# First version of a fused two-layer graph network kernel (degree-normalised aggregation, then conv/message/GRU block) in raw Bass with a token-based semaphore scheduler

A Trainium2 kernel in raw Bass, reviewed for correctness before it was run.

## The reference

~~~python
import numpy as np
import jax
import jax.numpy as jnp
def _softmax(x, axis=-1):
    return jax.nn.softmax(x, axis=axis)
def _gelu(x):
    return jax.nn.gelu(x, approximate=True)
def _silu(x):
    return jax.nn.silu(x)
def _sigmoid(x):
    return jax.nn.sigmoid(x)
def _layernorm(x, axis=-1, eps=1e-5):
    m = jnp.mean(x, axis=axis, keepdims=True)
    v = jnp.var(x, axis=axis, keepdims=True)
    return (x - m) / jnp.sqrt(v + eps)
def _scatter_add(tgt, idx, src, axis=0):
    return tgt.at[idx].add(src)
def _segment_sum(src, seg, n):
    return jax.ops.segment_sum(src, seg, n)
kernel_name = 'mk_adj_preln_d2_adj_256_422be1'
def setup_inputs(seed: int = 0):
    np.random.seed(seed)
    _w = jnp.asarray
    def _rec_inputs():
        import jax
        import jax.numpy as jnp
        _gk = jax.random.key(seed)
        x = -0.0002928 + 1 * jax.random.normal(jax.random.fold_in(_gk, 1), (64, 256, 256), jnp.float32)
        _a = jax.random.bernoulli(jax.random.fold_in(_gk, 2), 0.03125, (64, 256, 256))
        _a = jnp.logical_or(_a, jnp.swapaxes(_a, -1, -2))
        _a = jnp.logical_or(_a, jnp.eye(256, dtype=bool))
        _af = _a.astype(jnp.float32)
        _af = _af * jax.random.uniform(jax.random.fold_in(_gk, 3), (64, 256, 256), jnp.float32, 0.05, 1)
        adj = _af
        return x, adj
    x, adj = _rec_inputs()
    def _L0_gnn_setup():
        import jax, jax.numpy as jnp
        import numpy as np
        B, N, DIN, DOUT = (16, 1024, 256, 256)
        key = jax.random.key(seed)
        k1, k2, k3, k4 = jax.random.split(key, 4)
        x = jax.random.normal(k1, (B, N, DIN), dtype=jnp.float32)
        adj = jax.random.uniform(k2, (B, N, N), dtype=jnp.float32)
        W = jax.random.normal(k3, (DOUT, DIN), dtype=jnp.float32) * (1.0 / np.sqrt(DIN))
        b = jax.random.normal(k4, (DOUT,), dtype=jnp.float32) * 0.01
        return {'x': x, 'adj': adj, 'W': W, 'b': b}
    _L0_gnn_all = _L0_gnn_setup()
    _L0_gnn_in = {k: v for k, v in _L0_gnn_all.items() if k in ('W', 'b', )}
    del _L0_gnn_all
    def _L1_gnn_setup():
        import jax, jax.numpy as jnp
        import numpy as np
        from jax import lax
        DIM = 256
        EPS = 1e-05
        def _bn(h, g, b, m, v):
            scale = g / jnp.sqrt(v + EPS)
            return h * scale[None, :, None] + (b - m * scale)[None, :, None]
        def _conv1d(h, w, pad):
            return lax.conv_general_dilated(h, w, window_strides=(1,), padding=[(pad, pad)], dimension_numbers=('NCH', 'OIH', 'NCH'))
        key = jax.random.key(seed)
        ks = jax.random.split(key, 16)
        bs, n, d = (16, 2048, DIM)
        s = 0.05
        return {'x': jax.random.normal(ks[0], (bs, n, d), jnp.float32), 'mask': jnp.ones((bs, n, n), jnp.float32), 'w_se': jax.random.normal(ks[1], (3, d), jnp.float32) * s, 'b_se': jnp.zeros((3,), jnp.float32), 'conv1_w': jax.random.normal(ks[2], (d, d, 1), jnp.float32) * s, 'bn1_g': jnp.ones((d,), jnp.float32), 'bn1_b': jnp.zeros((d,), jnp.float32), 'bn1_m': jnp.zeros((d,), jnp.float32), 'bn1_v': jnp.ones((d,), jnp.float32), 'conv2_w': jax.random.normal(ks[3], (d, d, 17), jnp.float32) * s, 'bn2_g': jnp.ones((d,), jnp.float32), 'bn2_b': jnp.zeros((d,), jnp.float32), 'bn2_m': jnp.zeros((d,), jnp.float32), 'bn2_v': jnp.ones((d,), jnp.float32), 'w_msg': jax.random.normal(ks[4], (d, d), jnp.float32) * s, 'b_msg': jnp.zeros((d,), jnp.float32), 'w_ih': jax.random.normal(ks[5], (3 * d, 2 * d), jnp.float32) * s, 'b_ih': jnp.zeros((3 * d,), jnp.float32), 'w_hh': jax.random.normal(ks[6], (3 * d, d), jnp.float32) * s, 'b_hh': jnp.zeros((3 * d,), jnp.float32)}
    _L1_gnn_all = _L1_gnn_setup()
    _L1_gnn_in = {k: v for k, v in _L1_gnn_all.items() if k in ('w_se', 'b_se', 'conv1_w', 'bn1_g', 'bn1_b', 'bn1_m', 'bn1_v', 'conv2_w', 'bn2_g', 'bn2_b', 'bn2_m', 'bn2_v', 'w_msg', 'b_msg', 'w_ih', 'b_ih', 'w_hh', 'b_hh', )}
    del _L1_gnn_all
    return {
        "x": x,
        "adj": adj,
        "L0_gnn_W": _L0_gnn_in["W"],
        "L0_gnn_b": _L0_gnn_in["b"],
        "L1_gnn_w_se": _L1_gnn_in["w_se"],
        "L1_gnn_b_se": _L1_gnn_in["b_se"],
        "L1_gnn_conv1_w": _L1_gnn_in["conv1_w"],
        "L1_gnn_bn1_g": _L1_gnn_in["bn1_g"],
        "L1_gnn_bn1_b": _L1_gnn_in["bn1_b"],
        "L1_gnn_bn1_m": _L1_gnn_in["bn1_m"],
        "L1_gnn_bn1_v": _L1_gnn_in["bn1_v"],
        "L1_gnn_conv2_w": _L1_gnn_in["conv2_w"],
        "L1_gnn_bn2_g": _L1_gnn_in["bn2_g"],
        "L1_gnn_bn2_b": _L1_gnn_in["bn2_b"],
        "L1_gnn_bn2_m": _L1_gnn_in["bn2_m"],
        "L1_gnn_bn2_v": _L1_gnn_in["bn2_v"],
        "L1_gnn_w_msg": _L1_gnn_in["w_msg"],
        "L1_gnn_b_msg": _L1_gnn_in["b_msg"],
        "L1_gnn_w_ih": _L1_gnn_in["w_ih"],
        "L1_gnn_b_ih": _L1_gnn_in["b_ih"],
        "L1_gnn_w_hh": _L1_gnn_in["w_hh"],
        "L1_gnn_b_hh": _L1_gnn_in["b_hh"],
    }
def reference(x, adj, L0_gnn_W, L0_gnn_b, L1_gnn_w_se, L1_gnn_b_se, L1_gnn_conv1_w, L1_gnn_bn1_g, L1_gnn_bn1_b, L1_gnn_bn1_m, L1_gnn_bn1_v, L1_gnn_conv2_w, L1_gnn_bn2_g, L1_gnn_bn2_b, L1_gnn_bn2_m, L1_gnn_bn2_v, L1_gnn_w_msg, L1_gnn_b_msg, L1_gnn_w_ih, L1_gnn_b_ih, L1_gnn_w_hh, L1_gnn_b_hh):
    import jax
    import jax.numpy as jnp
    def _L0_gnn_ref(x, adj, W, b):
        import jax, jax.numpy as jnp
        import numpy as np
        B, N, DIN, DOUT = (16, 1024, 256, 256)
        n = adj.shape[-1]
        adj_hat = adj + jnp.eye(n, dtype=adj.dtype)
        deg = jnp.sum(adj_hat, axis=-1)
        d_inv_sqrt = jnp.where(deg > 0, deg ** (-0.5), 0.0)
        norm_adj = d_inv_sqrt[:, :, None] * adj_hat * d_inv_sqrt[:, None, :]
        agg = jnp.einsum('bnm,bmf->bnf', norm_adj, x)
        out = jnp.einsum('bnf,of->bno', agg, W) + b
        return jax.nn.relu(out)
    def _L1_gnn_ref(x, mask, w_se, b_se, conv1_w, bn1_g, bn1_b, bn1_m, bn1_v, conv2_w, bn2_g, bn2_b, bn2_m, bn2_v, w_msg, b_msg, w_ih, b_ih, w_hh, b_hh):
        import jax, jax.numpy as jnp
        import numpy as np
        from jax import lax
        DIM = 256
        EPS = 1e-05
        def _bn(h, g, b, m, v):
            scale = g / jnp.sqrt(v + EPS)
            return h * scale[None, :, None] + (b - m * scale)[None, :, None]
        def _conv1d(h, w, pad):
            return lax.conv_general_dilated(h, w, window_strides=(1,), padding=[(pad, pad)], dimension_numbers=('NCH', 'OIH', 'NCH'))
        d = x.shape[-1]
        xc = jnp.transpose(x, (0, 2, 1))
        h = _bn(_conv1d(xc, conv1_w, 0), bn1_g, bn1_b, bn1_m, bn1_v)
        h = jax.nn.relu(h)
        h = _bn(_conv1d(h, conv2_w, 8), bn2_g, bn2_b, bn2_m, bn2_v)
        x_conv = jnp.transpose(jax.nn.relu(h + xc), (0, 2, 1))
        s = x @ w_se.T + b_se
        sq = jnp.sum(s * s, axis=-1)
        dist = sq[:, :, None] + sq[:, None, :] - 2.0 * jnp.einsum('bnd,bmd->bnm', s, s)
        A = jnp.exp(-dist) * mask
        msg = jax.nn.relu(x @ w_msg.T + b_msg)
        x_nmp = jnp.einsum('bnm,bmd->bnd', A, msg)
        x_in = jnp.concatenate([x_conv, x_nmp], axis=-1)
        gi = x_in @ w_ih.T + b_ih
        gh = x @ w_hh.T + b_hh
        gi_r, gi_z, gi_n = (gi[..., :d], gi[..., d:2 * d], gi[..., 2 * d:])
        gh_r, gh_z, gh_n = (gh[..., :d], gh[..., d:2 * d], gh[..., 2 * d:])
        r = jax.nn.sigmoid(gi_r + gh_r)
        z = jax.nn.sigmoid(gi_z + gh_z)
        nn_ = jnp.tanh(gi_n + r * gh_n)
        return (1.0 - z) * nn_ + z * x
    h = jnp.maximum(_layernorm(x, axis=-1), 0.0)
    x = x + _L0_gnn_ref(h, adj, L0_gnn_W, L0_gnn_b)
    h = jnp.maximum(_layernorm(x, axis=-1), 0.0)
    x = x + _L1_gnn_ref(h, adj, L1_gnn_w_se, L1_gnn_b_se, L1_gnn_conv1_w, L1_gnn_bn1_g, L1_gnn_bn1_b, L1_gnn_bn1_m, L1_gnn_bn1_v, L1_gnn_conv2_w, L1_gnn_bn2_g, L1_gnn_bn2_b, L1_gnn_bn2_m, L1_gnn_bn2_v, L1_gnn_w_msg, L1_gnn_b_msg, L1_gnn_w_ih, L1_gnn_b_ih, L1_gnn_w_hh, L1_gnn_b_hh)
    return x
_drawn_inputs = setup_inputs
def setup_inputs(seed=0):
    import zlib
    import numpy as np
    out = dict(_drawn_inputs(seed))
    spreads = {'L1_gnn_b_se': (0.0, 0.8),
     'L1_gnn_bn1_g': (1.0, 0.2),
     'L1_gnn_bn1_b': (0.0, 0.1),
     'L1_gnn_bn1_m': (0.0, 0.1),
     'L1_gnn_bn1_v': (1.0, 0.6),
     'L1_gnn_bn2_g': (1.0, 0.2),
     'L1_gnn_bn2_b': (0.0, 0.512),
     'L1_gnn_bn2_m': (0.0, 0.408),
     'L1_gnn_bn2_v': (1.0, 0.6),
     'L1_gnn_b_msg': (0.0, 0.1),
     'L1_gnn_b_ih': (0.0, 0.31),
     'L1_gnn_b_hh': (0.0, 0.404)}
    factors = {'L0_gnn_b': 8.0}
    for name, (base, spread) in spreads.items():
        noise = np.random.default_rng([zlib.crc32(name.encode()), seed]).standard_normal(out[name].shape)
        drawn = base * np.exp(spread * noise) if base else spread * noise
        out[name] = jnp.asarray(drawn.astype(out[name].dtype))
    for name, factor in factors.items():
        out[name] = (out[name] * factor).astype(out[name].dtype)
    return out
~~~

## The kernel

A first version; none has passed the check yet.

The kernel runs both pre-norm layers for 64 graphs on one core. Part one does layer 0, the second norm, conv1, the message and distance kernel and the neighbour sum as a software pipeline over graphs. Part two does the 17-tap convolution as a 32-point DFT overlap-save, followed by the GRU gates. Most large products use a three-term float32r hi/lo split, and the frequency-domain conv weights are built on VectorE in the gaps of part one. A small `Queues` class records each operation per engine and turns named tokens into semaphore waits, with ring buffers reused through keys such as `("agg", b - 2)`.

~~~python
from contextlib import ExitStack
import numpy as np
import concourse.bass as bass
from concourse import mybir
F32 = mybir.dt.float32
F32R = mybir.dt.float32r
ACT = mybir.ActivationFunctionType
ALU = mybir.AluOpType
AX_X = mybir.AxisListType.X
NT = 32
EPS = 1e-5
TINY = 1e-30
def dft_table():
    f = np.zeros((128, 10, 32))
    t = np.arange(128)[:, None]
    s = t - 16 * np.arange(-1, 9)[None, :] + 8
    inside = (s >= 0) & (s < NT)
    for r in range(32):
        k = r if r < 16 else (16 if r == 16 else r - 16)
        v = np.cos(2 * np.pi * k * s / NT) if r <= 16 else -np.sin(2 * np.pi * k * s / NT)
        f[:, :, r] = np.where(inside, v, 0.0)
    return np.ascontiguousarray(f.reshape(128, 320).astype(np.float32))
def idft_table():
    g = np.zeros((4, 32, 4, 16))
    s = np.arange(16) + 8
    for r in range(32):
        k = r if r < 16 else (16 if r == 16 else r - 16)
        v = np.cos(2 * np.pi * k * s / NT) if r <= 16 else -np.sin(2 * np.pi * k * s / NT)
        v = v * ((1.0 if k in (0, 16) else 2.0) / NT)
        for q in range(4):
            g[q, r, q, :] = v
    return np.ascontiguousarray(g.reshape(128, 64).astype(np.float32))
class Queues:
    def __init__(self, nc, ctx):
        self.nc, self.ctx = nc, ctx
        self.q = {e: [] for e in ("sync", "scalar", "vector", "gpsimd", "tensor")}
        self.sems, self.count = {}, {}
        self.seen = {e: {} for e in self.q}
    def wait(self, eng, after):
        for name, v in after:
            if self.seen[eng].get(name, 0) < v:
                self.seen[eng][name] = v
                self.q[eng].append(lambda e, s=self.sems[name], v=v: e.wait_ge(s, v))
    def op(self, eng, name, build, after=(), inc=1):
        self.wait(eng, after)
        if name is None:
            self.q[eng].append(build)
            return None
        if name not in self.sems:
            self.sems[name] = self.ctx.enter_context(self.nc.semaphore(name.replace(".", "_")))
            self.count[name] = 0
        self.count[name] += inc
        self.q[eng].append(lambda e, s=self.sems[name]: build(e).then_inc(s, inc))
        return name, self.count[name]
    def run(self, eng, e):
        for build in self.q[eng]:
            build(e)
def gnn_kernel(nc, x, adj, w0t, w1mt, wset, wgt, w2r, bc, cols, ftab, gtab, eye, out):
    NB = x.shape[0]
    NP, NG = NB // 2, NB // 4
    x_v = x.rearrange("b (t p) c -> b p t c", p=128)
    adj_v = adj.rearrange("b (t p) m -> b p t m", p=128)
    out_v = out.rearrange("b (t p) c -> b p t c", p=128)
    x2_d = nc.dram_tensor("x2_d", (NB, 128, 512), F32, kind="Internal").ap()
    h1_d = nc.dram_tensor("h1_d", (NB, 128, 512), F32, kind="Internal").ap()
    xn_d = nc.dram_tensor("xn_d", (NP, 128, 2, 2, 256), F32, kind="Internal").ap()
    nm_d = nc.dram_tensor("nm_d", (NP, 2, 128, 2, 2, 256), F32, kind="Internal").ap()
    with ExitStack() as ctx:
        Q = Queues(nc, ctx)
        op = Q.op
        def sb(scope, name, shape, dt=F32):
            return scope.enter_context(nc.sbuf_tensor(name, shape, dt))
        P = [ctx.enter_context(nc.psum_tensor(f"P{i}", [128, 512], F32)) for i in range(8)]
        held = [[] for _ in P]
        turn = [0]
        def bank():
            k = turn[0] % 8
            turn[0] += 1
            return k, held[k]
        def mm3(lhs, rhs, o, first, last, pairs):
            steps = [(l, r) for l, r in pairs]
            n = 3 * len(steps)
            i = 0
            for l, r in steps:
                for a, c in ((0, 0), (0, 1), (1, 0)):
                    yield (lhs[a][l], rhs[c][r], o, first and i == 0, last and i == n - 1)
                    i += 1
        def products(name, steps, after):
            Q.wait("tensor", after)
            steps = list(steps)
            for i, (l, r, o, start, stop) in enumerate(steps):
                done = op("tensor", name if i == len(steps) - 1 else None,
                          lambda e, l=l, r=r, o=o, start=start, stop=stop:
                          e.matmul(o, l, r, start=start, stop=stop, skip_group_check=True))
            return done
        def turns(name, steps, after):
            Q.wait("tensor", after)
            for i, (o, a) in enumerate(steps):
                done = op("tensor", name if i == len(steps) - 1 else None,
                          lambda e, o=o, a=a: e.transpose(o, a, ident[:, :]))
            return done
        def act(name, o, i, func, after, bias=0.0, scale=1.0):
            return op("scalar", name, lambda e: e.activation(o, i, func, bias=bias, scale=scale), after)
        def copy(name, o, i, after):
            return op("scalar", name, lambda e: e.copy(o, i), after)
        def tt(name, o, a, b, alu, after, eng="vector"):
            return op(eng, name, lambda e: e.tensor_tensor(o, a, b, alu), after)
        def ts(name, o, a, s1, s2, op0, op1, after, eng="vector"):
            if op1 is None:
                return op(eng, name, lambda e: e.tensor_scalar(o, a, s1, None, op0), after)
            return op(eng, name, lambda e: e.tensor_scalar(o, a, s1, s2, op0, op1), after)
        def stt(name, o, a, s, b, op0, op1, after):
            return op("vector", name, lambda e: e.scalar_tensor_tensor(
                out=o, in0=a, scalar=s, in1=b, op0=op0, op1=op1), after)
        def load(name, o, i, after=()):
            return op("sync", name, lambda e: e.dma_start(o, i), after, inc=16)
        ident = sb(ctx, "ident", [128, 128])
        col = sb(ctx, "col", [128, 24])
        cold = sb(ctx, "cold", [128, 24])
        wf = sb(ctx, "wf", [128, 32, 2, 256])
        t_ident = load("ld.ident", ident[:, :], eye[:, 0:128])
        t_col = load("ld.col", col[:, 0:21], cols)
        p1 = ExitStack()
        w0 = [sb(p1, f"w0{h}", [128, 2, 256], F32R) for h in "hl"]
        w1m = [sb(p1, f"w1m{h}", [128, 2, 512], F32R) for h in "hl"]
        wse = [sb(p1, f"wse{h}", [128, 2, 128], F32R) for h in "hl"]
        b0 = sb(p1, "b0", [128, 256])
        b1m = sb(p1, "b1m", [128, 512])
        s2 = sb(p1, "s2", [128, 256])
        eye2 = sb(p1, "eye2", [128, 512])
        t_eye2 = load("ld.eye2", eye2[:, :], eye)
        half4 = sb(p1, "half4", [128, 4])
        eo1 = sb(p1, "eo1", [128, 512])
        tab = [sb(p1, f"tab{i}", [128, 512]) for i in range(2)]
        stage = ExitStack()
        st_w0 = sb(stage, "st_w0", [128, 2, 256])
        st_w1 = sb(stage, "st_w1", [128, 2, 512])
        st_se = sb(stage, "st_se", [128, 2, 128])
        half = sb(stage, "half", [128, 256])
        st_bc = sb(stage, "st_bc", [128, 8, 256])
        tl_bc = load("ld.bc", st_bc[:, :, :], bc)
        tl_w0 = load("ld.w0", st_w0[:, :, :], w0t.rearrange("(k p) n -> p k n", p=128))
        tl_w1 = load("ld.w1", st_w1[:, :, :], w1mt.rearrange("(k p) n -> p k n", p=128))
        tl_se = load("ld.se", st_se[:, :, :], wset.rearrange("(k p) n -> p k n", p=128))
        def rsqrt(name, o, a, after):
            h = half4 if a.shape[-1] <= 4 else half
            return tt(name, o, a, h[:, 0:a.shape[-1]], ALU.pow, [t_half] + after, eng="gpsimd")
        def split(tag, hi, lo, full, after):
            th = copy(f"{tag}.hi", hi, full, after)
            tl = tt(f"{tag}.lo", lo, full, hi, ALU.subtract, [th])
            return th, tl
        L0B, G1, B1, M1, V1, G2, V2, MB = range(8)
        _, t_w0 = split("w0", w0[0][:, :, :], w0[1][:, :, :], st_w0[:, :, :], [tl_w0])
        _, t_wse = split("wse", wse[0][:, :, :], wse[1][:, :, :], st_se[:, :, :], [tl_se])
        t_b0 = ts("b0", b0[:, :], st_bc[:, L0B, :], 0.0, None, ALU.add, None, [tl_bc])
        op("gpsimd", None, lambda e: e.memset(half4[:, :], -0.5))
        t_half = op("gpsimd", "half", lambda e: e.memset(half[:, :], -0.5))
        t = ts("bn1.v", st_bc[:, V1, :], st_bc[:, V1, :], EPS, None, ALU.add, None, [tl_bc])
        t = rsqrt("bn1.rs", st_bc[:, V1, :], st_bc[:, V1, :], [t])
        t_s1 = tt("bn1.s", st_bc[:, V1, :], st_bc[:, V1, :], st_bc[:, G1, :], ALU.mult, [t])
        t = tt("bn1.m", st_bc[:, M1, :], st_bc[:, M1, :], st_bc[:, V1, :], ALU.mult, [t_s1])
        t = tt("bn1.b", b1m[:, 0:256], st_bc[:, B1, :], st_bc[:, M1, :], ALU.subtract, [t])
        t_b1m = ts("bmsg", b1m[:, 256:512], st_bc[:, MB, :], 0.0, None, ALU.add, None, [tl_bc])
        t = ts("bn2.v", s2[:, :], st_bc[:, V2, :], EPS, None, ALU.add, None, [tl_bc])
        t = rsqrt("bn2.rs", s2[:, :], s2[:, :], [t])
        t_s2 = tt("bn2.s", s2[:, :], s2[:, :], st_bc[:, G2, :], ALU.mult, [t])
        for k in range(2):
            t = tt("w1.s", st_w1[:, k, 0:256], st_w1[:, k, 0:256], st_bc[:, V1, :], ALU.mult, [t_s1, tl_w1])
        _, t_w1m = split("w1m", w1m[0][:, :, :], w1m[1][:, :, :], st_w1[:, :, :], [t])
        t = ts("c.v", cold[:, 0:2], col[:, 6:8], EPS, None, ALU.add, None, [t_col])
        t = rsqrt("c.rs", cold[:, 0:2], cold[:, 0:2], [t])
        t = tt("c.s", cold[:, 2:4], cold[:, 0:2], col[:, 0:2], ALU.mult, [t])
        t = tt("c.m", cold[:, 4:6], cold[:, 2:4], col[:, 4:6], ALU.mult, [t])
        t_b2 = tt("c.b", cold[:, 6:8], col[:, 2:4], cold[:, 4:6], ALU.subtract, [t])
        t = tt("c.rz", cold[:, 8:12], col[:, 8:12], col[:, 14:18], ALU.add, [t_col])
        t = ts("c.hrz", cold[:, 12:16], cold[:, 8:12], 0.5, None, ALU.mult, None, [t])
        t = ts("c.hn", cold[:, 16:18], col[:, 18:20], 0.5, None, ALU.mult, None, [t_col])
        t_cold = ts("c.se2", cold[:, 18:19], col[:, 20:21], 2.0, None, ALU.mult, None, [t_col])
        bse, bse2 = col[:, 20:21], cold[:, 18:19]
        stage_done = [t_w0, t_wse, t_b0, t_b1m, t_s2, t_w1m]
        stage.close()
        raw = sb(p1, "raw", [128, 17, 2, 256])
        t_raw = load("ld.raw", raw[:, :, :, :], w2r, stage_done)
        r2 = raw[:, :, :, :].rearrange("p k c o -> p k (c o)")
        wf2 = wf[:, :, :, :].rearrange("p f c o -> p f (c o)")
        def freq_weights():
            t = None
            for k in range(17):
                for c in range(2):
                    t = tt("f.w", raw[:, k, c, :], raw[:, k, c, :], s2[:, :], ALU.mult, [t_raw, t_s2])
                    yield
            even, odd = {0: r2[:, 8, :]}, {}
            for j in range(1, 9):
                odd[j] = eo1[:, :] if j == 1 else r2[:, 9 - j, :]
                t1 = tt("f.o", odd[j], r2[:, 8 + j, :], r2[:, 8 - j, :], ALU.subtract, [t])
                t = tt("f.e", r2[:, 8 + j, :], r2[:, 8 + j, :], r2[:, 8 - j, :], ALU.add, [t1])
                even[j] = r2[:, 8 + j, :]
                yield
                yield
            for f in range(9):
                for fun, src, lo_f in ((np.cos, even, 0), (np.sin, odd, 1)):
                    if f < lo_f:
                        continue
                    parts = []
                    for par in range(2):
                        terms = [(src[j], float(fun(2 * np.pi * f * j / NT)))
                                 for j in range(9) if j % 2 == par and j in src]
                        if f in (0, 8):
                            terms = [(s, round(c)) for s, c in terms]
                        terms = [(s, float(c)) for s, c in terms if c != 0.0]
                        parts.append(terms)
                    both = f not in (8,)
                    if fun is np.cos:
                        lo_slot, hi_slot = f, 16 - f
                    else:
                        lo_slot, hi_slot = 16 + f, 32 - f
                    if not both:
                        dst = [wf2[:, lo_slot, :]]
                        terms = parts[0] + parts[1]
                        t = ts("f.t", dst[0], terms[0][0], terms[0][1], None, ALU.mult, None, [t])
                        yield
                        for s, c in terms[1:]:
                            t = stt("f.t", dst[0], s, c, dst[0], ALU.mult, ALU.add, [t])
                            yield
                        continue
                    for par in range(2):
                        d = tab[par][:, :]
                        s, c = parts[par][0] if parts[par] else (None, None)
                        t = ts("f.t", d, s, c, None, ALU.mult, None, [t])
                        yield
                        for s, c in parts[par][1:]:
                            t = stt("f.t", d, s, c, d, ALU.mult, ALU.add, [t])
                            yield
                    t1 = tt("f.t", wf2[:, lo_slot, :], tab[0][:, :], tab[1][:, :], ALU.add, [t])
                    yield
                    if fun is np.cos:
                        t = tt("f.t", wf2[:, hi_slot, :], tab[0][:, :], tab[1][:, :], ALU.subtract, [t1])
                    else:
                        t = tt("f.t", wf2[:, hi_slot, :], tab[1][:, :], tab[0][:, :], ALU.subtract, [t1])
                    yield
        weights = freq_weights()
        xs = [sb(p1, f"xs{i}", [128, 2, 256]) for i in range(3)]
        as_ = [sb(p1, f"as{i}", [128, 2, 256]) for i in range(2)]
        hd = sb(p1, "hd", [128, 2, 256])
        hdx = [[sb(p1, f"hd{h}{i}", [128, 2, 256], F32R) for h in "hl"] for i in range(2)]
        at = [sb(p1, f"at{i}", [128, 512]) for i in range(3)]
        ah = sb(p1, "ah", [128, 512])
        aj = [[sb(p1, f"aj{h}{i}", [128, 512], F32R) for h in "hl"] for i in range(1)]
        ag = [[sb(p1, f"ag{h}{i}", [128, 512], F32R) for h in "hl"] for i in range(1)]
        x2 = [sb(p1, f"x2{i}", [128, 2, 256]) for i in range(2)]
        xn = sb(p1, "xn", [128, 2, 256])
        xt = [sb(p1, f"xt{i}", [128, 512]) for i in range(2)]
        xx = [[sb(p1, f"xx{h}{i}", [128, 512], F32R) for h in "hl"] for i in range(2)]
        tcm = sb(p1, "tcm", [128, 2, 512])
        h1 = [sb(p1, f"h1{i}", [128, 2, 256]) for i in range(1)]
        ms = [[sb(p1, f"ms{h}{i}", [128, 2, 256], F32R) for h in "hl"] for i in range(2)]
        uu = [sb(p1, f"uu{i}", [128, 256]) for i in range(2)]
        vv = [sb(p1, f"vv{i}", [128, 256]) for i in range(2)]
        af = sb(p1, "af", [128, 512])
        ax = [[sb(p1, f"ax{h}{i}", [128, 512], F32R) for h in "hl"] for i in range(1)]
        nm = [[sb(p1, f"nm{h}{i}", [128, 512], F32R) for h in "hl"] for i in range(1)]
        sm = [sb(p1, f"sm{i}", [128, 64]) for i in range(2)]
        for i in range(2):
            op("vector", None, lambda e, i=i: e.memset(uu[i][32:64, :], -1.0))
            t_ones = op("vector", "ones", lambda e, i=i: e.memset(vv[i][64:96, :], -1.0))
        T = {}
        def tk(*keys):
            return [T[k] for k in keys if k in T and T[k] is not None]
        def loads(b):
            s = b % 3
            T["x", b] = load(f"ld.x{s}", xs[s][:, :, :], x_v[b], tk(("x2", b - 3)))
            T["a", b] = load(f"ld.a{b % 2}", as_[b % 2][:, :, :], adj_v[b], tk(("ajt", b - 2), ("deg", b - 2)))
        def norm(tag, b, src, base, after, smt):
            st = smt[:, base:base + 12].rearrange("p (t s) -> p t s", t=2)
            mv = smt[:, base + 12:base + 16].rearrange("p (t s) -> p t s", t=2)
            for i in range(2):
                t = op("vector", f"{tag}.st", lambda e, i=i: e.bn_stats(st[:, i, :], src[:, i, :]), after)
            for i in range(2):
                t2 = op("vector", f"{tag}.ag", lambda e, i=i: e.bn_aggr(mv[:, i, :], st[:, i, :]), [t])
            t3 = ts(f"{tag}.v", smt[:, base + 16:base + 18], mv[:, :, 1], EPS, None, ALU.add, None, [t2])
            return mv[:, :, 0], t3
        def prep(b):
            s, z, smt = b % 3, b % 2, sm[b % 2]
            mean, t_v = norm("n0", b, xs[s], 0, tk(("x", b), ("hd", b - 2), ("xn", b - 2), ("u", b - 2)), smt)
            deg, dd = smt[:, 18:20], smt[:, 22:24]
            rs, dp = smt[:, 28:30], smt[:, 30:32]
            sd, sbias = smt[:, 24:26], smt[:, 26:28]
            t = op("vector", "deg", lambda e: e.tensor_reduce(smt[:, 20:22], as_[b % 2][:, :, :], AX_X, ALU.add),
                   tk(("a", b)))
            T["deg", b] = t
            t_d = ts("degm", deg, smt[:, 20:22], 1.0, TINY, ALU.add, ALU.max, [t])
            t = rsqrt("rs0", smt[:, 28:32], smt[:, 16:20], [t_v, t_d])
            t = stt("dd", dd, smt[:, 20:22], -1.0, dp, ALU.is_gt, ALU.mult, [t])
            t = tt("sd", sd, rs, dd, ALU.mult, [t])
            t = stt("sbias", sbias, mean, -1.0, sd, ALU.mult, ALU.mult, [t])
            for i in range(2):
                T["hd", b] = act("hd", hd[:, i, :], xs[s][:, i, :], ACT.Relu, [t] + tk(("hdlo", b - 1)),
                                 bias=sbias[:, i:i + 1], scale=sd[:, i:i + 1])
            T["hdhi", b] = copy("hdhi", hdx[z][0][:, :, :], hd[:, :, :], tk(("hd", b), ("agg", b - 2)))
            T["hdlo", b] = tt("hdlo", hdx[z][1][:, :, :], hd[:, :, :], hdx[z][0][:, :, :], ALU.subtract,
                              tk(("hdhi", b), ("agg", b - 2)), eng="gpsimd")
        def halves(tag, b, pair, k, after, wait):
            T[tag + "hi", b] = copy(tag + "hi", pair[0], P[k][:, :], [after] + wait)
            T[tag + "lo", b] = tt(tag + "lo", pair[1], P[k][:, :], pair[0], ALU.subtract,
                                  tk((tag + "hi", b)) + wait)
            held[k] = [T[tag + "lo", b]]
        def adj_turn(b):
            s = b % 3
            k, free = bank()
            T["ajt", b] = turns("ajt", [(P[k][:, m * 256 + n * 128:m * 256 + n * 128 + 128],
                                         as_[b % 2][:, n, m * 128:m * 128 + 128])
                                        for m in range(2) for n in range(2)], free + tk(("a", b)) + [t_ident])
            T["raw", b] = copy("raw", at[s][:, :], P[k][:, :], tk(("ajt", b), ("am", b - 3)))
            T["ah", b] = tt("ah", ah[:, :], P[k][:, :], eye2[:, :], ALU.add, tk(("raw", b), ("ajlo", b - 1)) + [t_eye2])
            held[k] = tk(("ah", b))
            T["ajhi", b] = copy("ajhi", aj[0][0][:, :], ah[:, :], tk(("ah", b), ("agg", b - 1)))
            T["ajlo", b] = tt("ajlo", aj[0][1][:, :], ah[:, :], aj[0][0][:, :], ALU.subtract,
                              tk(("ajhi", b), ("agg", b - 1)))
        def agg(b):
            z = b % 2
            k, free = bank()
            steps = []
            for f in range(2):
                steps += mm3([{m: h[:, m, f * 128:f * 128 + 128] for m in range(2)} for h in hdx[z]],
                             [{m: h[:, m * 256:m * 256 + 256] for m in range(2)} for h in aj[0]],
                             P[k][:, f * 256:f * 256 + 256], True, True, [(0, 0), (1, 1)])
            T["agg", b] = products("agg", steps, free + tk(("hdlo", b), ("hdhi", b), ("ajlo", b)))
            halves("ag", b, [h[:, :] for h in ag[0]], k, T["agg", b], tk(("out0", b - 1)))
        def out0(b):
            s, z, smt = b % 3, b % 2, sm[b % 2]
            k, free = bank()
            steps = []
            for n in range(2):
                steps += mm3([{f: h[:, f * 256 + n * 128:f * 256 + n * 128 + 128] for f in range(2)} for h in ag[0]],
                             [{f: h[:, f, :] for f in range(2)} for h in w0],
                             P[k][:, n * 256:n * 256 + 256], True, True, [(0, 0), (1, 1)])
            t_o = T["out0", b] = products("out0", steps, free + tk(("aglo", b)) + [t_w0])
            dd = smt[:, 22:24]
            for n in range(2):
                t = stt("u", x2[z][:, n, :], P[k][:, n * 256:n * 256 + 256], dd[:, n:n + 1], b0[:, :],
                        ALU.mult, ALU.add, [t_o, t_b0] + tk(("sx2", b - 2), ("xn", b - 2)))
            T["u", b] = t
            held[k] = [t]
            T["x2", b] = stt("x2", x2[z][:, :, :], x2[z][:, :, :], 0.0, xs[s][:, :, :], ALU.max, ALU.add, [t])
            T["sx2", b] = load(f"st.x2{z}", x2_d[b], x2[z][:, :, :].rearrange("p t c -> p (t c)"), tk(("x2", b)))
            mean, t_v = norm("n1", b, x2[z], 32, tk(("x2", b)), smt)
            rs, bias = smt[:, 52:54], smt[:, 50:52]
            t = rsqrt("rs1", rs, smt[:, 48:50], [t_v])
            t = stt("n1.b", bias, mean, -1.0, rs, ALU.mult, ALU.mult, [t])
            for i in range(2):
                T["xn", b] = act("xn", xn[:, i, :], x2[z][:, i, :], ACT.Relu, [t] + tk(("xnt", b - 1)),
                                 bias=bias[:, i:i + 1], scale=rs[:, i:i + 1])
        def xn_turn(b):
            z = b % 2
            k, free = bank()
            t = T["xnt", b] = turns("xnt", [(P[k][:, c * 256 + i * 128:c * 256 + i * 128 + 128],
                                             xn[:, i, c * 128:c * 128 + 128])
                                            for c in range(2) for i in range(2)], free + tk(("xn", b)))
            T["xt", b] = copy("xt", xt[z][:, :], P[k][:, :], [t] + tk(("sxt", b - 2), ("xxlo", b - 2)))
            held[k] = [T["xt", b]]
            T["xxhi", b] = copy("xxhi", xx[z][0][:, :], xt[z][:, :], tk(("xt", b), ("cm", b - 2), ("s", b - 2)))
            T["xxlo", b] = tt("xxlo", xx[z][1][:, :], xt[z][:, :], xx[z][0][:, :], ALU.subtract,
                              tk(("xxhi", b), ("cm", b - 2), ("s", b - 2)))
            T["sxt", b] = load(f"st.xt{z}", xn_d[b // 2][:, :, b % 2, :],
                               xt[z][:, :].rearrange("p (c t) -> p c t", c=2), tk(("xt", b)))
        def conv1_msg(b):
            z = b % 2
            for i in range(2):
                k, free = bank()
                steps = mm3([{c: h[:, c * 256 + i * 128:c * 256 + i * 128 + 128] for c in range(2)} for h in xx[z]],
                            [{c: h[:, c, :] for c in range(2)} for h in w1m],
                            P[k][:, :], True, True, [(0, 0), (1, 1)])
                T["cm", b] = products("cm", steps, free + tk(("xxlo", b)) + [t_w1m])
                t = tt("tcm", tcm[:, i, :], P[k][:, :], b1m[:, :], ALU.add,
                       tk(("cm", b), ("h1", b - 1), ("mslo", b - 1)) + [t_b1m])
                held[k] = [t]
            T["tcm", b] = t
            k, free = bank()
            steps = mm3([{c: h[:, c, :] for c in range(2)} for h in wse],
                        [{c: h[:, c * 256:c * 256 + 256] for c in range(2)} for h in xx[z]],
                        P[k][:, 0:256], True, True, [(0, 0), (1, 1)])
            t = T["s", b] = products("s", steps, free + [t_wse])
            wait = [t, t_col, t_cold, t_ones] + tk(("dist", b - 2))
            act(None, vv[z][0:32, :], P[k][0:32, 0:256], ACT.Identity, wait, bias=bse[0:32, :])
            act(None, uu[z][0:32, :], P[k][0:32, 0:256], ACT.Identity, wait, bias=bse2[0:32, :], scale=2.0)
            act(None, vv[z][32:64, :], P[k][32:64, 0:256], ACT.Square, wait, bias=bse[32:64, :])
            T["uv", b] = act("uv", uu[z][64:96, :], P[k][64:96, 0:256], ACT.Square, wait, bias=bse[64:96, :])
            held[k] = [T["uv", b]]
            T["mshi", b] = act("mshi", ms[z][0][:, :, :], tcm[:, :, 256:512], ACT.Relu,
                               tk(("tcm", b), ("nmp", b - 2)))
            T["mslo", b] = stt("mslo", ms[z][1][:, :, :], tcm[:, :, 256:512], 0.0, ms[z][0][:, :, :],
                               ALU.max, ALU.subtract, tk(("mshi", b), ("nmp", b - 2)))
            T["h1", b] = act("h1", h1[0][:, :, :], tcm[:, :, 0:256], ACT.Relu, tk(("tcm", b), ("sh1", b - 1)))
            T["sh1", b] = load("st.h1", h1_d[b], h1[0][:, :, :].rearrange("p t c -> p (t c)"), tk(("h1", b)))
        def dist(b):
            z = b % 2
            k, free = bank()
            steps = [(uu[z][0:96, m * 128:m * 128 + 128], vv[z][0:96, :], P[k][:, m * 256:m * 256 + 256], True, True)
                     for m in range(2)]
            t = T["dist", b] = products("dist", steps, free + tk(("uv", b)))
            T["af", b] = act("af", af[:, :], P[k][:, :], ACT.Exp, [t] + tk(("axlo", b - 1)))
            held[k] = [T["af", b]]
            T["am", b] = tt("am", af[:, :], af[:, :], at[b % 3][:, :], ALU.mult, tk(("af", b), ("raw", b)))
            T["axhi", b] = copy("axhi", ax[0][0][:, :], af[:, :], tk(("am", b), ("nmp", b - 1)))
            T["axlo", b] = tt("axlo", ax[0][1][:, :], af[:, :], ax[0][0][:, :], ALU.subtract,
                              tk(("axhi", b), ("nmp", b - 1)), eng="gpsimd")
        def nmp(b):
            z = b % 2
            k, free = bank()
            steps = []
            for d in range(2):
                steps += mm3([{m: h[:, m, d * 128:d * 128 + 128] for m in range(2)} for h in ms[z]],
                             [{m: h[:, m * 256:m * 256 + 256] for m in range(2)} for h in ax[0]],
                             P[k][:, d * 256:d * 256 + 256], True, True, [(0, 0), (1, 1)])
            t = T["nmp", b] = products("nmp", steps, free + tk(("mslo", b), ("axlo", b), ("axhi", b)))
            halves("nm", b, [h[:, :] for h in nm[0]], k, t, tk(("snm0", b - 1), ("snm1", b - 1)))
            for h in range(2):
                T[f"snm{h}", b] = load(f"st.nm{h}", nm_d[b // 2, h][:, :, b % 2, :],
                                       nm[0][h][:, :].bitcast(F32).rearrange("p (c t) -> p c t", c=2),
                                       tk(("nmlo", b) if h else ("nmhi", b)))
        loads(0)
        loads(1)
        prep(0)
        for i in range(NB + 2):
            if i + 2 < NB:
                loads(i + 2)
            if i < NB:
                adj_turn(i)
            if 0 <= i - 2:
                conv1_msg(i - 2)
            if i < NB:
                agg(i)
            if 0 <= i - 2:
                dist(i - 2)
            if 0 <= i - 1 < NB:
                xn_turn(i - 1)
            if i < NB:
                out0(i)
                if i + 1 < NB:
                    prep(i + 1)
            if 0 <= i - 2:
                nmp(i - 2)
            for _ in range(-(-260 // NB)):
                next(weights, None)
        for _ in weights:
            pass
        t_wf = ("f.t", Q.count["f.t"])
        part1 = tk(("nmlo", NB - 1), ("nmp", NB - 1), ("axlo", NB - 1), ("h1", NB - 1), ("mslo", NB - 1)) + [t_wf]
        for b in (NB - 2, NB - 1):
            part1 += tk(("sx2", b), ("sxt", b), ("sh1", b), ("snm0", b), ("snm1", b))
        p1.close()
        for e in Q.q:
            Q.wait(e, part1)
        wg = [sb(ctx, f"wg{h}", [128, 6, 768], F32R) for h in "hl"]
        ft = [sb(ctx, f"ft{h}", [128, 320], F32R) for h in "hl"]
        gt = sb(ctx, "gt", [128, 64])
        xf = sb(ctx, "xf", [128, 2, 16, 3, 4, 16])
        stage = ExitStack()
        st_wg = sb(stage, "st_wg", [128, 4, 768])
        st_ft = sb(stage, "st_ft", [128, 320])
        stage.close()
        yf = sb(ctx, "yf", [128, 2, 64, 2, 16])
        h1f = [sb(ctx, f"h1f{i}", [128, 512]) for i in range(2)]
        h1x = [sb(ctx, f"h1x{h}", [128, 512], F32R) for h in "hl"]
        yt = [sb(ctx, f"yt{i}", [128, 4, 256]) for i in range(1)]
        xnf = [sb(ctx, f"xnf{i}", [128, 2, 2, 256]) for i in range(2)]
        xnx = [sb(ctx, f"xnx{h}", [128, 2, 512], F32R) for h in "hl"]
        nmx = [sb(ctx, f"nmx{h}", [128, 2, 512], F32R) for h in "hl"]
        xct = sb(ctx, "xct", [128, 2, 256])
        xcx = [sb(ctx, f"xcx{h}", [128, 2, 2, 256], F32R) for h in "hl"]
        tr = sb(ctx, "tr", [128, 512])
        tz = sb(ctx, "tz", [128, 512])
        gn = sb(ctx, "gn", [128, 512])
        nn = sb(ctx, "nn", [128, 512])
        oo = sb(ctx, "oo", [128, 2, 2, 256])
        x2l = [sb(ctx, f"x2l{i}", [128, 512]) for i in range(1)]
        osb = [sb(ctx, f"osb{i}", [128, 512]) for i in range(1)]
        t_f = load("ld.ft", st_ft[:, :], ftab)
        t_g = load("ld.gt", gt[:, :], gtab)
        _, t_ft = split("ft", ft[0][:, :], ft[1][:, :], st_ft[:, :], [t_f])
        def gru_weights():
            for c in range(6):
                t = load(f"ld.wg{c % 4}", st_wg[:, c % 4, :], wgt.rearrange("(k p) n -> k p n", p=128)[c],
                         [T["wg", c - 4]] if c >= 4 else [])
                th = copy("wg.hi", wg[0][:, c, :], st_wg[:, c % 4, :], [t])
                T["wg", c] = tt("wg.lo", wg[1][:, c, :], st_wg[:, c % 4, :], wg[0][:, c, :], ALU.subtract, [th])
        b2, hrz, hn_b, n_b = cold[:, 6:8], cold[:, 12:16], cold[:, 16:18], col[:, 12:14]
        def load_h1(b):
            T["lh1", b] = load(f"ld.h1{b % 2}", h1f[b % 2][:, :], h1_d[b], tk(("h1xlo", b - 2)))
        def load_pair(p):
            T["lxn", p] = load(f"ld.xn{p % 2}", xnf[p % 2][:, :, :, :], xn_d[p], tk(("dl", p - 2)))
        def load_nm(p):
            for h in range(2):
                T[f"lnm{h}", p] = load(f"ld.nm{h}", nmx[h][:, :, :].bitcast(F32),
                                       nm_d[p, h].rearrange("p c i t -> p c (i t)"), tk(("gru", p - 1)))
        def dft(b):
            j = b % 4
            T["h1xhi", b] = copy("h1xhi", h1x[0][:, :], h1f[b % 2][:, :], tk(("lh1", b), ("dft", b - 1)))
            T["h1xlo", b] = tt("h1xlo", h1x[1][:, :], h1f[b % 2][:, :], h1x[0][:, :], ALU.subtract,
                               tk(("h1xhi", b), ("dft", b - 1)), eng="gpsimd")
            for c in range(2):
                k, free = bank()
                steps = []
                for i in range(2):
                    steps += mm3([{0: h[:, i * 256 + c * 128:i * 256 + c * 128 + 128]} for h in h1x],
                                 [{0: f[:, 32:320] if i == 0 else f[:, 0:288]} for f in ft],
                                 P[k][:, 0:288] if i == 0 else P[k][:, 224:512], i == 0, i == 1, [(0, 0)])
                t = T["dft", b] = products("dft", steps, free + tk(("h1xlo", b), ("h1xhi", b)) + [t_ft])
                wait = [t] + tk(("frq", b // 4 - 1))
                pv = P[k][:, :].rearrange("p (t q f) -> p f q t", t=16, q=2, f=16)
                T["xf", b] = copy("xf", xf[:, c, :, 1:3, j, :], pv, wait)
                held[k] = tk(("xf", b))
                T["xfn", b] = ts("xfn", xf[:, c, :, 0, j, :], xf[:, c, :, 2, j, :], -1.0, None, ALU.mult, None,
                                 wait + tk(("xf", b)))
        def freq(g, u):
            f4, o = u // 2, u % 2
            k, free = bank()
            steps = []
            for i in range(4):
                f = 4 * f4 + i
                mov = [xf[:, c, f, :, :, :].rearrange("p q b t -> p (q b t)") for c in range(2)]
                w = lambda slot, c: wf[:, slot, c, o * 128:o * 128 + 128]
                r = P[k][:, i * 128:i * 128 + 128]
                if f == 0:
                    steps += [(w(0, c), mov[c][:, 64:128], r[:, 0:64], c == 0, c == 1) for c in range(2)]
                    steps += [(w(16, c), mov[c][:, 128:192], r[:, 64:128], c == 0, c == 1) for c in range(2)]
                else:
                    for c in range(2):
                        steps += [(w(f, c), mov[c][:, 64:192], r, c == 0, False),
                                  (w(16 + f, c), mov[c][:, 0:128], r, False, c == 1)]
            t = T["frq", g] = products("frq", steps, free + [t_wf] + tk(*[("xf", 4 * g + j) for j in range(4)],
                                                                      *[("xfn", 4 * g + j) for j in range(4)]))
            dst = yf[:, o, :, :, 4 * f4:4 * f4 + 4].rearrange("p x q f -> p q x f")
            src = P[k][:, :].rearrange("p (f q x) -> p q x f", f=4, q=2)
            wait = [t] + tk(("ytt", 4 * g - 1))
            if u % 2:
                T["yfv", g] = op("vector", "yfv", lambda e: e.tensor_copy(dst, src), wait)
                held[k] = [T["yfv", g]]
            else:
                T["yfa", g] = copy("yfa", dst, src, wait)
                held[k] = [T["yfa", g]]
        def idft(b):
            g, j, p, i = b // 4, b % 4, b // 2, b % 2
            toks = []
            for a in range(2):
                k, free = bank()
                steps = []
                for q in range(2):
                    for o in range(2):
                        w = 16 * j + 8 * a + 4 * q
                        src = yf[:, o, w:w + 4, :, :].rearrange("p t q f -> p (t q f)")
                        steps.append((P[k][:, q * 256 + o * 128:q * 256 + o * 128 + 128], src))
                t = T["ytt", b] = turns("ytt", steps, free + tk(("yfa", g), ("yfv", g)))
                dst = yt[0][:, 2 * a:2 * a + 2, :].rearrange("p q o -> p (q o)")
                wait = [t] + tk(("idf", b - 1))
                if a:
                    t = op("vector", "yt1", lambda e, dst=dst, k=k: e.tensor_copy(dst, P[k][:, :]), wait)
                else:
                    t = copy("yt0", dst, P[k][:, :], wait)
                held[k] = [t]
                toks.append(t)
            T["yt", b] = toks
        def idft2(b):
            g, j, p, i = b // 4, b % 4, b // 2, b % 2
            k, free = bank()
            steps = [(yt[0][:, q, o * 128:o * 128 + 128], gt[:, :],
                      P[k][:, o * 256 + q * 64:o * 256 + q * 64 + 64], True, True)
                     for o in range(2) for q in range(4)]
            t = T["idf", b] = products("idf", steps, free + T["yt", b] + [t_g])
            for o in range(2):
                t2 = stt("xct", xct[:, o, :], P[k][:, o * 256:o * 256 + 256], b2[:, o:o + 1],
                         xnf[p % 2][:, o, i, :], ALU.add, ALU.add,
                         [t, t_b2] + tk(("lxn", p), ("xclo", b - 1), ("xchi", b - 1)))
            held[k] = [t2]
            T["xchi", b] = act("xchi", xcx[0][:, :, i, :], xct[:, :, :], ACT.Relu, [t2] + tk(("gru", p - 1)))
            T["xclo", b] = stt("xclo", xcx[1][:, :, i, :], xct[:, :, :], 0.0, xcx[0][:, :, i, :],
                               ALU.max, ALU.subtract, tk(("xchi", b), ("gru", p - 1)))
        def split_xn(p):
            src = xnf[p % 2][:, :, :, :].rearrange("p c i t -> p c (i t)")
            T["xnhi", p] = copy("xnhi", xnx[0][:, :, :], src, tk(("lxn", p), ("gru", p - 1)))
            T["xnlo", p] = tt("xnlo", xnx[1][:, :, :], src, xnx[0][:, :, :], ALU.subtract,
                              tk(("xnhi", p), ("gru", p - 1)), eng="gpsimd")
        def gru(p):
            xc = [h[:, :, :, :].rearrange("p c i t -> p c (i t)") for h in xcx]
            mov = [{**{c: xc[h][:, c, :] for c in range(2)}, **{2 + c: nmx[h][:, c, :] for c in range(2)},
                    **{4 + c: xnx[h][:, c, :] for c in range(2)}} for h in range(2)]
            xv = xnf[p % 2]
            for o in range(2):
                def gate(name, n, blocks, after):
                    k, free = bank()
                    w = [{c: h[:, c, n * 256 + o * 128:n * 256 + o * 128 + 128] for c in range(6)} for h in wg]
                    t = products(name, mm3(w, mov, P[k][:, :], True, True, [(c, c) for c in blocks]), free + after)
                    return k, t
                of_xn = tk(("xnlo", p), ("xnhi", p), ("wg", 5))
                of_nm = tk(("lnm0", p), ("lnm1", p))
                of_xc = tk(*[(n, 2 * p + i) for n in ("xchi", "xclo") for i in range(2)])
                kh, th = gate("g.hn", 2, [4, 5], of_xn)
                t_g2 = act("gn", gn[:, :], P[kh][:, :], ACT.Identity, [th] + tk(("nn", p, 1 - o)), scale=0.5,
                           bias=hn_b[:, o:o + 1])
                held[kh] = [t_g2]
                kr, t = gate("g.r", 0, [4, 5, 2, 3, 0, 1], of_xn + of_nm + of_xc)
                t_r = act("tr", tr[:, :], P[kr][:, :], ACT.Tanh, [t] + tk(("e", p, 1 - o)), scale=0.5,
                          bias=hrz[:, o:o + 1])
                held[kr] = [t_r]
                ki, t_in = gate("g.in", 2, [2, 3, 0, 1], [])
                t = stt("v", gn[:, :], tr[:, :], 1.0, gn[:, :], ALU.add, ALU.mult, [t_r, t_g2])
                t = tt("w", gn[:, :], gn[:, :], P[ki][:, :], ALU.add, [t, t_in])
                held[ki] = [t]
                t_n = T["nn", p, o] = act("nn", nn[:, :], gn[:, :], ACT.Tanh, [t] + tk(("oo", p, 1 - o)),
                                          bias=n_b[:, o:o + 1])
                kz, t = gate("g.z", 1, [4, 5, 2, 3, 0, 1], [])
                T["gru", p] = t
                t_z = act("tz", tz[:, :], P[kz][:, :], ACT.Tanh, [t] + tk(("oo", p, 1 - o)), scale=0.5,
                          bias=hrz[:, 2 + o:3 + o])
                held[kz] = [t_z]
                t = tt("dl", tr[:, :], xv[:, o, :, :].rearrange("p i t -> p (i t)"), nn[:, :], ALU.subtract, [t_n])
                T["dl", p] = t
                t = T["e", p, o] = stt("e", tz[:, :], tz[:, :], 1.0, tr[:, :], ALU.add, ALU.mult, [t, t_z])
                T["oo", p, o] = stt("oo", oo[:, o, :, :].rearrange("p i t -> p (i t)"), tz[:, :], 0.5, nn[:, :],
                                    ALU.mult, ALU.add, [t] + tk(("ot", 2 * p - 1)))
            for o in range(2):
                for n in ("nn", "e", "oo"):
                    T[n, p + 1, o] = T[n, p, o]
        def out1(b):
            p, i = b // 2, b % 2
            T["lx2", b] = load("ld.x2", x2l[0][:, :], x2_d[b], tk(("osb", b - 1)))
            k, free = bank()
            steps = [(P[k][:, t * 256 + o * 128:t * 256 + o * 128 + 128], oo[:, o, i, t * 128:t * 128 + 128])
                     for t in range(2) for o in range(2)]
            t = T["ot", b] = turns("ot", steps, free + tk(("oo", p, 0), ("oo", p, 1)))
            T["osb", b] = tt("osb", osb[0][:, :], P[k][:, :], x2l[0][:, :], ALU.add, [t] + tk(("lx2", b), ("so", b - 1)))
            held[k] = [T["osb", b]]
            T["so", b] = load("st.out", out_v[b], osb[0][:, :].rearrange("p (t c) -> p t c", t=2), tk(("osb", b)))
        for b in range(2):
            load_h1(b)
        load_pair(0)
        load_nm(0)
        for b in range(4):
            dft(b)
            if b + 2 < NB:
                load_h1(b + 2)
        gru_weights()
        T["ytt", -1] = T["wg", 5]
        for g in range(NG):
            more = g + 1 < NG
            load_pair(2 * g + 1)
            for u in range(8):
                freq(g, u)
                if g and u in (2, 4):
                    out1(4 * g - 2 + (u - 2) // 2)
            split_xn(2 * g)
            for h in range(2):
                p = 2 * g + h
                for i in range(2):
                    b = 2 * p + i
                    if more:
                        dft(b + 4)
                        if b + 6 < NB:
                            load_h1(b + 6)
                    idft(b)
                    if h and i == 0:
                        out1(4 * g)
                    if h and i == 1:
                        out1(4 * g + 1)
                    idft2(b)
                gru(p)
                if p + 1 < NP:
                    load_nm(p + 1)
                if h == 0:
                    split_xn(p + 1)
                    if p + 2 < NP:
                        load_pair(p + 2)
        out1(NB - 2)
        out1(NB - 1)
        Q.wait("sync", [(n, v) for n, v in Q.count.items() if n.startswith("st.")])
        block = ctx.enter_context(nc.Block())
        @block.sync
        def _(e):
            Q.run("sync", e)
        @block.scalar
        def _(e):
            Q.run("scalar", e)
        @block.vector
        def _(e):
            Q.run("vector", e)
        @block.gpsimd
        def _(e):
            Q.run("gpsimd", e)
        @block.tensor
        def _(e):
            Q.run("tensor", e)
def kernel(**inputs):
    import concourse.bacc as bacc
    from concourse.bass_utils import run_bass_kernel_spmd
    a = {k: np.asarray(v) for k, v in inputs.items()}
    rows = lambda v: np.broadcast_to(v[None, :], (128, 256))
    wse = np.zeros((256, 128), np.float32)
    bse = np.zeros((128, 1), np.float32)
    for base in (0, 32, 64):
        wse[:, base:base + 3] = a["L1_gnn_w_se"].T
        bse[base:base + 3, 0] = a["L1_gnn_b_se"]
    by_part = lambda v: v.reshape(-1, 128).T
    arrays = {
        "x": a["x"],
        "adj": a["adj"],
        "w0t": a["L0_gnn_W"].T,
        "w1mt": np.concatenate([a["L1_gnn_conv1_w"][:, :, 0].T, a["L1_gnn_w_msg"].T], axis=1),
        "wset": wse,
        "wgt": np.concatenate([a["L1_gnn_w_ih"].T, a["L1_gnn_w_hh"].T], axis=0),
        "w2r": a["L1_gnn_conv2_w"].transpose(1, 2, 0).reshape(2, 128, 17, 256).transpose(1, 2, 0, 3),
        "bc": np.stack([rows(a[n]) for n in (
            "L0_gnn_b", "L1_gnn_bn1_g", "L1_gnn_bn1_b", "L1_gnn_bn1_m", "L1_gnn_bn1_v",
            "L1_gnn_bn2_g", "L1_gnn_bn2_v", "L1_gnn_b_msg")], axis=1),
        "cols": np.concatenate([by_part(a[n]) for n in (
            "L1_gnn_bn2_g", "L1_gnn_bn2_b", "L1_gnn_bn2_m", "L1_gnn_bn2_v", "L1_gnn_b_ih", "L1_gnn_b_hh")]
            + [bse], axis=1),
        "ftab": dft_table(),
        "gtab": idft_table(),
        "eye": np.eye(256, dtype=np.float32).reshape(2, 128, 256).transpose(1, 0, 2).reshape(128, 512),
    }
    arrays = {f"in_{k}": np.ascontiguousarray(v) for k, v in arrays.items()}
    nc = bacc.Bacc("TRN2", target_bir_lowering=False, num_devices=1)
    args = [nc.dram_tensor(n, v.shape, mybir.dt.from_np(v.dtype), kind="ExternalInput").ap()
            for n, v in arrays.items()]
    out = nc.dram_tensor("out", a["x"].shape, F32, kind="ExternalOutput").ap()
    gnn_kernel(nc, *args, out)
    r = run_bass_kernel_spmd(nc, [arrays], core_ids=[0])
    return r.results[0]["out"]
~~~

## The check

The check is the build for the chip, then a run in the instruction-level simulator with its race detector on. The run must end, and the outputs must be finite and agree with the reference within bounds. The ways it can end:

A. it passes
B. a data race: two accesses to the same memory (SBUF, PSUM or DRAM) that nothing orders, a PSUM bank conflict among them
C. a semaphore race: a wait that different increments can meet, or an increment or clear that is not ordered with a wait and can change what the wait sees
D. deadlock or hang: instructions wait on each other for ever, whether the build finds the cycle, the simulator stops, or the run times out
E. NaN or inf turns up in an output or on the way
F. wrong values: finite, but they differ from the reference by more than the check allows
G. a read of memory that was never written or still holds another tile's data, or an access out of bounds
H. the build refuses the kernel: no space, an operand or instruction that the hardware rules do not allow, or a check of the builder such as low-precision accumulation
I. the chip stops the program with an error

## The review, before the run

**Ordering rule.** Each wait names an operation recorded earlier, and every engine replays its queue in recording order. No cyclic wait is therefore possible. The weak side is `tk`, which returns `[T[k] for k in keys if k in T ...]`. A key whose producer is not yet recorded vanishes silently, so each reuse key must be checked against emission order.

**Least trusted: `loads` and the `as_` ring.** `as_` has two slots. The load of graph b into `as_[b % 2]` waits on `tk(("ajt", b - 2), ("deg", b - 2))`. The trip calls `loads(i + 2)` first and `adj_turn(i)` after it. For b = i + 2 the key is `("ajt", i)`, which `adj_turn(i)` has not yet set.
- At i = 0, `("deg", 0)` exists from `prep(0)`, but `("ajt", 0)` does not. The DMA of graph 2 into `as_[0]` waits only for the VectorE row sum.
- TensorE's four transposes of `as_[0]` wait for `ld.a0` ≥ 16, and no wait on SyncE follows from them.
- The pattern repeats on every trip up to i = 61. The other sync wait there, `("x2", i - 1)`, comes from `out0(i - 1)`, which precedes `ajt(i)` on TensorE.
- `deg(i)` does not depend on `ajt(i)` either.

This is an unordered write after read on SBUF. `xs` escapes it: it has three slots and waits on `("x2", b - 3)`, recorded one trip earlier.

**Other part-one reuse keys, all recorded in time:**
- `at`: `am` b-3. `aj`: `agg` b-1. `ag`: `out0` b-1.
- `xn`: `xnt` b-1, because `xn_turn(i-1)` precedes `out0(i)`.
- `xx`: `cm`/`s` b-2. `tcm`: `h1`/`mslo` b-1. `uu`/`vv`: `dist` b-2.
- `ms`: `nmp` b-2. `ax`: `nmp` b-1. `sm`: `hd`, `u`, `xn` b-2.

**Part two.**
- `yf` deliberately covers the closed `st_wg`/`st_ft`. `T["ytt", -1] = T["wg", 5]` holds its first writes.
- `xf` waits for `frq` of the previous group, `oo` for `ot` 2p-1, `xnf` for `dl` p-2, and `nmx` for `gru` p-1.
- All engines wait on `part1` before SBUF is reused. The last two graphs' stores cover both parity semaphores.

**PSUM.** Eight banks rotate and `held[k]` carries the last reader. Where ScalarE and VectorE read one bank, the second waits for the first. In `dft` the second window starts with the flag off: columns 224:288 accumulate, and 288:512 find clear bits and overwrite. This is the per-bank written-bit rule of the Trainium skill's PSUM page.

**Semaphores.** There are about 150 names against the 256 on the core, of which some are reserved. Each name belongs to one engine or one DMA slot, with at most one DMA in flight per name.

**Space.** Part one needs about 66,240 + 145,936 = 212,176 bytes per partition. The Trainium skill's SBUF page leaves about 208 KiB, or 212,992. That is tight, but it fits. Part two needs about 210,368.

**Build.** GpSimd `ALU.pow` and float32r outputs are plausible but not proven by the code. `nmx` is filled through `bitcast(F32)` and read as float32r, so a producer check could object. VectorE never takes two PSUM inputs.

**Maths.**
- The transposed adjacency plus `eye2` matches the aggregation.
- `uu`/`vv` over 96 rows give 2s·s − sq − sq.
- The even/odd tap folding, slots 16−f and 32−f, the sign plane of `xf`, and the `gtab` layout all agree with the reference.
- The tanh forms of r and z are right.

**Uninitialised reads.** All 96 rows of `uu` and `vv` are written, and `cold` is written before use.

Chances: A 2%, B 80%, C 1%, D 1%, E 1%, F 3%, G 1%, H 10%, I 1%.

Forecast: B.

## The result

The version failed with a data race.

~~~text
RaceCondition: Single-core race (core 0)
WRITE(as0) without proper synchronization with prior op READ(as0) which is PE instruction #1, but this WRITE is only synchronized with PE instructions through #0. The current op is SDMA packets on HWDGE queue of SP (qSPDynamicHW) engines 0,1,2,3,4,5,6,7,8,9,10,11,12,13,14,15 (#13 on engine 0).
Prior Instruction I-13291 :  PE Matmult wait:S[ld_ident]>=16 out=[dt.float32@P0_set:[[512, 128], [1, 128]]] in=[dt.float32@ident_set:[[128, 128], [1, 128]], dt.float32@as0_set:[[512, 128], [1, 128]]] start_tensor_calc=True stop_tensor_calc=True is_transpose=True tile_size=(128, 128) tile_position=(0, 0) 
Current Instruction I-72 :  SP DMACopy wait:S[deg]>=1 out=[dt.float32@as0_set:[[512, 128], [256, 2], [1, 256]]] in=[dt.float32@in_adj_set+131072:[[256, 128], [32768, 2], [1, 256]]] queue=qSPDynamicHW mode=Copy oob_is_err=True cce_op=AluOpType.bypass single_packet=False ant_dge_precooked=True  update:S[ld_a0]+=16
~~~

## The repair

A later version passed the same check. Against the failing version:

~~~diff
--- before.py
+++ after.py
@@ -422,10 +422,10 @@
         loads(1)
         prep(0)
         for i in range(NB + 2):
+            if i < NB:
+                adj_turn(i)
             if i + 2 < NB:
                 loads(i + 2)
-            if i < NB:
-                adj_turn(i)
             if 0 <= i - 2:
                 conv1_msg(i - 2)
             if i < NB:
~~~

## Why

**The fault.** `as_` has two slots, so graph b reuses the slot of graph b - 2. The reuse is guarded in `loads` by `tk(("ajt", b - 2), ("deg", b - 2))`. Two engines read the slot: TensorE in the `ajt` transposes and VectorE in the `deg` row sum. Both tokens are needed.

`tk` is `[T[k] for k in keys if k in T and T[k] is not None]`, so a key that has not been recorded yet is dropped without complaint. In the failing loop the trip ran `loads(i + 2)` first and `adj_turn(i)` second. For b = i + 2 the first key is `("ajt", i)`, which only `adj_turn(i)` records. The guard therefore shrank to `("deg", i)` on every trip that loads, which is i = 0 to 61 for 64 graphs.

**How the message arises.**
- The source of the reported DMA is `in_adj_set+131072`. One adjacency matrix is 256 × 256 = 65,536 elements, so this is graph 2, loaded into `as_[0]` on trip i = 0.
- Counting sync DMAs from zero gives ident, col, eye2, bc, w0, w1, se, raw, x0, a0, x1, a1, x2, a2. The load of graph 2's adjacency is number 13, which agrees with `#13 on engine 0`.
- Its only printed wait is `S[deg]>=1`, the token left by `prep(0)`. The other key of the trip, `("x2", -1)`, does not exist.
- The prior read takes `as0` at offset 0 and writes `P0` at offset 0. That is the m = 0, n = 0 transpose of `adj_turn(0)`.
- Earlier waits on the sync queue (`stage_done`) name VectorE operations only. Nothing before this DMA ties SyncE to any transpose, hence `only synchronized with PE instructions through #0`.
- `deg` cannot stand in for `ajt`. Both wait for the load of graph 0, and neither waits for the other.

**The repair.** The diff moves the two lines `if i < NB:` and `adj_turn(i)` above the `loads(i + 2)` block. This is one move, and all of it belongs to the cure. When `loads(i + 2)` now runs, `T["ajt", i]` exists, so the DMA waits for the semaphore that the last of the four transposes increments. TensorE completes matmuls in program order, so the earlier three are covered too.

It is a cure and not a silencing: a real wait enters the sync queue. `loads` records only on the sync queue, and `adj_turn` records only on TensorE, ScalarE and VectorE. The swap therefore leaves each engine's instruction order unchanged and adds only that wait.

`adj_turn(i)` loses nothing by going first. Its input `("a", i)` was recorded two trips earlier or before the loop, and its reuse keys for b - 1 and b - 3 come from earlier trips. The new wait closes no cycle, because `ajt` of graph i depends only on work recorded before it.

**Not settled.** The message shown names one race. That the same hole was open on trips 1 to 61 follows from the code; no run shows it.

## On a chip

It could do harm: the Trainium skill's architecture overview says that engines run in parallel, synchronise only through semaphores, and that unsynchronised access to the same memory is a real hazard. If TensorE lagged, the new adjacency could land before or during the transposes, and graph i would then use part or all of graph i + 2's matrix with no error raised. Whether the timing would ever allow this is not shown; the delay of about 0.6 µs before the first byte of a DMA issued from SyncE may hide it.

## The review in hindsight

The review found the fault and predicted the letter. The deciding step was its first paragraph, which turned `tk` from a helper into a suspect: a key "whose producer is not yet recorded vanishes silently, so each reuse key must be checked against emission order". The reuse keys that the review lists were then checked against that order.

For `as_` it set `loads(i + 2)` against `adj_turn(i)` and wrote that "`("ajt", 0)` does not" exist at i = 0. It named the very pair that the tool reported: the load of graph 2 into `as_[0]`, held only by the row sum, against the transposes of `as_[0]`.

It also closed two ways in which the order might have held by accident. The latest TensorE work that the `("x2", i - 1)` wait covers is `out0(i - 1)`, which lies before `ajt(i)`. And `deg(i)` does not depend on `ajt(i)`.

The 10% it left on a build refusal, over GpSimd `ALU.pow` and the `bitcast(F32)` fill of `nmx`, did not materialise. The simulator ran far enough to report the race, and the later version passed with those lines unchanged.

## What to carry to other kernels

Where a scheduler looks tokens up by key and skips missing ones, a reuse guard works only if its producer is recorded before the consumer. For every ring, write down the trip and the position in the trip at which each key is set, and compare it with where the key is read. Prefetch calls at the top of a loop deserve this first, since a two-slot ring filled two trips ahead needs the current trip's reader already recorded. If one buffer has readers on two engines, a wait on one of them covers the other only where the reader waited on is itself ordered after the other.
